# Expert block: the first two row groups of tile 0 moved ahead of the steady loop on VectorE, ScalarE and TensorE

A Trainium2 kernel in raw Bass, reviewed for correctness before it was run.

## The reference

~~~python
import numpy as np
import jax
import jax.numpy as jnp
def _softmax(x, axis=-1):
    return jax.nn.softmax(x, axis=axis)
def _gelu(x):
    return jax.nn.gelu(x, approximate=True)
def _silu(x):
    return jax.nn.silu(x)
def _sigmoid(x):
    return jax.nn.sigmoid(x)
def _layernorm(x, axis=-1, eps=1e-05):
    m = jnp.mean(x, axis=axis, keepdims=True)
    v = jnp.var(x, axis=axis, keepdims=True)
    return (x - m) / jnp.sqrt(v + eps)
def _scatter_add(tgt, idx, src, axis=0):
    return tgt.at[idx].add(src)
def _segment_sum(src, seg, n):
    return jax.ops.segment_sum(src, seg, n)
kernel_name = 'mk_xattn_ffn_d1_seqx_r2_be86ed'
def setup_inputs(seed: int=0):
    np.random.seed(seed)
    _w = jnp.asarray
    def _rec_inputs():
        import jax
        import jax.numpy as jnp
        _rk = jax.random.key(seed)
        x = 7.22e-05 + 1 * jax.random.normal(jax.random.fold_in(_rk, 1), (2, 2048, 512), jnp.float32)
        _lenS = 2048 - jax.random.randint(jax.random.fold_in(_rk, 7), (2,), 0, max(1, 2048 // 4) + 1, jnp.int32)
        _lenS2 = 77 - jax.random.randint(jax.random.fold_in(_rk, 8), (2,), 0, max(1, 77 // 4) + 1, jnp.int32)
        _ctx_1024P = jax.random.normal(jax.random.fold_in(_rk, 11), (2, 16, 512), jnp.float32)
        _ctx_1024c = jax.random.dirichlet(jax.random.fold_in(_rk, 511), 0.3 * jnp.ones((16,), jnp.float32), (2, 77))
        _ctx_1024t = jnp.einsum('bsk,bkd->bsd', _ctx_1024c, _ctx_1024P)
        _ctx_1024t = _ctx_1024t * jax.lax.rsqrt(jnp.mean(jnp.square(_ctx_1024t)) + 1e-12) * 0.953939
        ctx_1024 = 4.13588e-05 + 0.999923 * (_ctx_1024t + 0.3 * jax.random.normal(jax.random.fold_in(_rk, 611), (2, 77, 512), jnp.float32))
        _validS = jnp.arange(2048)[None, :] < _lenS[:, None]
        _validS2 = jnp.arange(77)[None, :] < _lenS2[:, None]
        _causal = jnp.tril(jnp.ones((2048, 2048), dtype=bool))
        mask_Bx1x1xS2_ff1 = jnp.where(jnp.ones((2, 1, 1, 77), dtype=bool), 1.0, 0.0).astype(jnp.float32)
        return (x, ctx_1024, mask_Bx1x1xS2_ff1)
    x, ctx_1024, mask_Bx1x1xS2_ff1 = _rec_inputs()
    def _L0_xattn_setup():
        import jax, jax.numpy as jnp
        import numpy as np
        B, S, D, H = (4, 1024, 512, 16)
        HD = D // H
        key = jax.random.key(seed)
        ks = jax.random.split(key, 11)
        scale = 1.0 / np.sqrt(D)
        inp = {'query': jax.random.normal(ks[0], (B, S, D), jnp.float32), 'key': jax.random.normal(ks[1], (B, S, D), jnp.float32), 'value': jax.random.normal(ks[2], (B, S, D), jnp.float32), 'mask': jnp.ones((B, 1, 1, S), jnp.float32), 'wq': jax.random.normal(ks[3], (D, D), jnp.float32) * scale, 'bq': jnp.zeros((D,), jnp.float32), 'wk': jax.random.normal(ks[4], (D, D), jnp.float32) * scale, 'bk': jnp.zeros((D,), jnp.float32), 'wv': jax.random.normal(ks[5], (D, D), jnp.float32) * scale, 'bv': jnp.zeros((D,), jnp.float32), 'wo': jax.random.normal(ks[6], (D, D), jnp.float32) * scale, 'bo': jnp.zeros((D,), jnp.float32)}
        return inp
    _L0_xattn_all = _L0_xattn_setup()
    _L0_xattn_in = {k: v for k, v in _L0_xattn_all.items() if k in ('wq', 'bq', 'wk', 'bk', 'wv', 'bv', 'wo', 'bo')}
    del _L0_xattn_all
    def _L0_ffn_setup():
        import jax, jax.numpy as jnp
        import numpy as np
        H = 8
        KD = 128
        TOPK = 8
        NUM_KEYS = 128
        N_EXPERTS = NUM_KEYS * NUM_KEYS
        N_DIM = 512
        BN_EPS = 1e-05
        def gelu_new(x):
            c = jnp.sqrt(jnp.asarray(2.0 / jnp.pi, x.dtype))
            return 0.5 * x * (1.0 + jnp.tanh(c * (x + 0.044715 * x * x * x)))
        key = jax.random.key(seed)
        ks = jax.random.split(key, 5)
        b, s = (2, 512)
        x = jax.random.normal(ks[0], (b, s, N_DIM), dtype=jnp.float32)
        w_q = jax.random.normal(ks[1], (N_DIM, 2 * H * KD), dtype=jnp.float32) * 0.02
        bn_gamma = jnp.ones((2 * H * KD,), dtype=jnp.float32)
        bn_beta = jnp.zeros((2 * H * KD,), dtype=jnp.float32)
        keys = jax.random.normal(ks[2], (H, NUM_KEYS, 2, KD), dtype=jnp.float32) * 0.02
        down_embed = jax.random.normal(ks[3], (N_EXPERTS, N_DIM), dtype=jnp.float32) * 0.02
        up_embed = jax.random.normal(ks[4], (N_EXPERTS, N_DIM), dtype=jnp.float32) * 0.02
        return {'x': x, 'w_q': w_q, 'bn_gamma': bn_gamma, 'bn_beta': bn_beta, 'keys': keys, 'down_embed': down_embed, 'up_embed': up_embed}
    _L0_ffn_all = _L0_ffn_setup()
    _L0_ffn_in = {k: v for k, v in _L0_ffn_all.items() if k in ('w_q', 'bn_gamma', 'bn_beta', 'keys', 'down_embed', 'up_embed')}
    del _L0_ffn_all
    return {'x': x, 'ctx_1024': ctx_1024, 'mask_Bx1x1xS2_ff1': mask_Bx1x1xS2_ff1, 'L0_xattn_wq': _L0_xattn_in['wq'], 'L0_xattn_bq': _L0_xattn_in['bq'], 'L0_xattn_wk': _L0_xattn_in['wk'], 'L0_xattn_bk': _L0_xattn_in['bk'], 'L0_xattn_wv': _L0_xattn_in['wv'], 'L0_xattn_bv': _L0_xattn_in['bv'], 'L0_xattn_wo': _L0_xattn_in['wo'], 'L0_xattn_bo': _L0_xattn_in['bo'], 'L0_ffn_w_q': _L0_ffn_in['w_q'], 'L0_ffn_bn_gamma': _L0_ffn_in['bn_gamma'], 'L0_ffn_bn_beta': _L0_ffn_in['bn_beta'], 'L0_ffn_keys': _L0_ffn_in['keys'], 'L0_ffn_down_embed': _L0_ffn_in['down_embed'], 'L0_ffn_up_embed': _L0_ffn_in['up_embed']}
def reference(x, ctx_1024, mask_Bx1x1xS2_ff1, L0_xattn_wq, L0_xattn_bq, L0_xattn_wk, L0_xattn_bk, L0_xattn_wv, L0_xattn_bv, L0_xattn_wo, L0_xattn_bo, L0_ffn_w_q, L0_ffn_bn_gamma, L0_ffn_bn_beta, L0_ffn_keys, L0_ffn_down_embed, L0_ffn_up_embed):
    import jax
    import jax.numpy as jnp
    def _L0_xattn_ref(query, key, value, mask, wq, bq, wk, bk, wv, bv, wo, bo):
        import jax, jax.numpy as jnp
        import numpy as np
        B, S, D, H = (4, 1024, 512, 16)
        HD = D // H
        b = query.shape[0]
        q = query @ wq + bq
        k = key @ wk + bk
        v = value @ wv + bv
        def split_heads(x):
            return x.reshape(b, -1, H, HD).transpose(0, 2, 1, 3)
        q, k, v = (split_heads(q), split_heads(k), split_heads(v))
        score = jnp.einsum('bhqd,bhkd->bhqk', q, k) / jnp.sqrt(jnp.float32(HD))
        score = score + (1.0 - mask) * -1000000000.0
        alpha = jax.nn.softmax(score, axis=-1)
        context = jnp.einsum('bhqk,bhkd->bhqd', alpha, v)
        context = context.transpose(0, 2, 1, 3).reshape(b, -1, D)
        return context @ wo + bo
    def _L0_ffn_ref(x, w_q, bn_gamma, bn_beta, keys, down_embed, up_embed):
        import jax, jax.numpy as jnp
        import numpy as np
        H = 8
        KD = 128
        TOPK = 8
        NUM_KEYS = 128
        N_EXPERTS = NUM_KEYS * NUM_KEYS
        N_DIM = 512
        BN_EPS = 1e-05
        def gelu_new(x):
            c = jnp.sqrt(jnp.asarray(2.0 / jnp.pi, x.dtype))
            return 0.5 * x * (1.0 + jnp.tanh(c * (x + 0.044715 * x * x * x)))
        b, n, d = x.shape
        q = jnp.einsum('bnd,de->bne', x, w_q)
        mean = jnp.mean(q, axis=(0, 1))
        var = jnp.var(q, axis=(0, 1))
        q = (q - mean) * jax.lax.rsqrt(var + BN_EPS) * bn_gamma + bn_beta
        q = q.reshape(b, n, 2, H, KD).transpose(2, 0, 1, 3, 4)
        sim = jnp.einsum('pbnhd,hkpd->pbnhk', q, keys)
        sx, ix = jax.lax.top_k(sim[0], TOPK)
        sy, iy = jax.lax.top_k(sim[1], TOPK)
        all_scores = (sx[..., :, None] + sy[..., None, :]).reshape(b, n, H, TOPK * TOPK)
        all_indices = (ix[..., :, None] * NUM_KEYS + iy[..., None, :]).reshape(b, n, H, TOPK * TOPK)
        scores, pk = jax.lax.top_k(all_scores, TOPK)
        indices = jnp.take_along_axis(all_indices, pk, axis=-1)
        wd = down_embed[indices]
        wu = up_embed[indices]
        h = jnp.einsum('bnd,bnhkd->bnhk', x, wd)
        h = gelu_new(h)
        h = jax.nn.softmax(scores, axis=-1) * h
        out = jnp.einsum('bnhk,bnhkd->bnd', h, wu)
        return out
    x = x + _L0_xattn_ref(_layernorm(x, axis=-1), ctx_1024, ctx_1024, mask_Bx1x1xS2_ff1, L0_xattn_wq, L0_xattn_bq, L0_xattn_wk, L0_xattn_bk, L0_xattn_wv, L0_xattn_bv, L0_xattn_wo, L0_xattn_bo)
    x = x + _L0_ffn_ref(_layernorm(x, axis=-1), L0_ffn_w_q, L0_ffn_bn_gamma, L0_ffn_bn_beta, L0_ffn_keys, L0_ffn_down_embed, L0_ffn_up_embed)
    return x
_drawn_inputs = setup_inputs
def setup_inputs(seed=0):
    import zlib
    import numpy as np
    out = dict(_drawn_inputs(seed))
    spreads = {'L0_xattn_bq': (0.0, 0.349),
     'L0_xattn_bk': (0.0, 0.8),
     'L0_xattn_bv': (0.0, 0.1),
     'L0_xattn_bo': (0.0, 0.1),
     'L0_ffn_bn_gamma': (1.0, 0.6),
     'L0_ffn_bn_beta': (0.0, 0.8)}
    factors = {'L0_ffn_w_q': 8.0, 'L0_ffn_keys': 8.0, 'L0_ffn_down_embed': 8.0, 'L0_ffn_up_embed': 8.0}
    for name, (base, spread) in spreads.items():
        noise = np.random.default_rng([zlib.crc32(name.encode()), seed]).standard_normal(out[name].shape)
        drawn = base * np.exp(spread * noise) if base else spread * noise
        out[name] = jnp.asarray(drawn.astype(out[name].dtype))
    for name, factor in factors.items():
        out[name] = (out[name] * factor).astype(out[name].dtype)
    return out
~~~

## The kernel before

This version passed the check below.

Parts that the change does not touch are left out, as marked.

~~~python
import math
from contextlib import ExitStack
import concourse.bass as bass
from concourse import mybir
F32 = mybir.dt.float32
BF16 = mybir.dt.bfloat16
U32 = mybir.dt.uint32
ALU = mybir.AluOpType
ACT = mybir.ActivationFunctionType
AX = mybir.AxisListType
P = 128
B, S, D = 2, 2048, 512
SK, H = 77, 16
HD = D // H
NT = B * S // P
TPB = S // P
KC = D // P
G = 4
GK = G * SK
PH, NK, TOP = 8, 128, 8
NM = 2 * PH
QD = NM * P
NPICK = PH * TOP
LN_EPS = 1e-5
BN_EPS = 1e-5
QSCALE = float(HD) ** -0.5
NCH = -(-H * SK // P)
CH = 3
FIRST_HEAD = [min(c * P // SK, H - CH) for c in range(NCH)]
VW = CH * HD
CHUNK_GROUPS = [range(c, min(c + 4, NCH)) for c in range(0, NCH, 4)]
NG = len(CHUNK_GROUPS)
SLOTS = 32
HALF = TOP // 2
HALVES = NPICK // HALF
GROUPS = SLOTS // HALF + 1
RING = 4
def xattn_peer(nc, x, x_T, ctxT, mask, wq, bq, wk, bk, wv, bv, v_keep, wo, bo,
# ... lines 39 to 41 left out
    with ExitStack() as persistent:
        def maker(stack, block=""):
            def sb(name, shape, dt=F32):
                return stack.enter_context(nc.sbuf_tensor(block + name, shape, dt))
            def ps(name, shape, dt=F32):
                return stack.enter_context(nc.psum_tensor(block + name, shape, dt))
            def sem(name):
                return stack.enter_context(nc.semaphore(block + name))
# ... lines 50 to 78 left out
        with ExitStack() as own:
            attention_block(nc, maker(own, "attention_"), banks, xsum, inv_tokens, x_v, x_T, ctxT, mask,
                            wq, bq, wk, bk, wv, bv, v_keep, wo, bo, x2_dram, w_q, w_qT, attn_w, k_sb,
                            v_pack, qT, ident, ones, minus_half, x2_all, mean_var2, rstd2, wq2, wq2T, w_in)
        with ExitStack() as own:
            expert_block(nc, maker(own, "expert_"), banks, table, x2_dram, out_v, keysT, gammaT, betaT,
                         rows, wq2, wq2T, cov, mu_row, junk, q_norm, amat, bias_row, ones,
                         ident, minus_half, mean_var2, rstd2, w_in)
def attention_block(nc, make, banks, xsum, inv_tokens, x_v, x_T, ctxT, mask, wq, bq, wk, bk, wv, bv,
                    v_keep, wo, bo, x2_dram, w_q, w_qT, attn_w, k_sb, v_pack, qT, ident, ones, minus_half,
                    x2_all, mean_var2, rstd2, wq2, wq2T, w_in):
    sb, ps, sem = make
# ... lines 91 to 95 left out
    def early(parts, tiles, shape):
        first = [next(late) for _ in range(tiles)][0]
        n = math.prod(shape)
        names = " ".join("abc"[:len(shape)])
        return x2_all[0:parts, first * D:first * D + n]\
            .rearrange(f"p ({names}) -> p {names}", **dict(zip("abc", shape)))
    ctx_sb = early(P, 2, [KC, B * SK])
# ... lines 103 to 126 left out
    Q_BANK, PROBT_BANK, ATT_BANK, OUT_BANK = 0, 4, 6, 7
    att_ps = banks[:, ATT_BANK, :].rearrange("p (c n) -> p c n", c=KC)
    out_ps = banks[:, OUT_BANK, :]
    V_BANK, K_BANK = 1, 4
    PACK_BANKS = (3, 1, 2, 4)
# ... lines 132 to 140 left out
    names = """ident_zero ident_made centre_made repeat_made bq_spread mask_made k_made k_biased
        mean_made centred bias_done bias_kept v_made v_biased packed pack_kept
        stats_done stats_aggr stats_eps rstd_done q_done qT_done score_done masked max_done exp_done
        sum_done rsum_done normed pad_made probT_turned probT_done att_part attT_done wo_done xr_bias
# ... lines 145 to 149 left out
    def by_row(tile):
        view = tile.rearrange("p (g r) k -> p r g k", r=G)
        return [view[:, r] for r in range(G)]
    def score_bank(first, r):
        return banks[:, first + r, 0:KC * SK].rearrange("p (g k) -> p g k", g=KC)
    with nc.Block() as block:
        @block.sync
# ... lines 157 to 199 left out
        def _(pool):
# ... lines 201 to 214 left out
            def norm_x2(b):
# ... lines 216 to 222 left out
                pool.tensor_tensor(xsum, xsum, x2, ALU.add).then_inc(ev["xsum_done"], 1)
            pool.memset(ident[:, :], 0.0).then_inc(ev["ident_zero"], 1)
            pool.memset(minus_half[:, :], -0.5)
            pool.memset(ones[:, :], 1.0)
            pool.memset(centre[:, :], QSCALE / D).then_inc(ev["centre_made"], 1)
            pool.wait_ge(ev["ident_zero"], 1)
            pool.affine_select(out=ident[:, :], in_=ident[:, :], compare_op=ALU.not_equal, fill=1.0,
                               base=0, pattern=[[-1, P]], channel_multiplier=1)\
                .then_inc(ev["ident_made"], 1)
# ... lines 232 to 247 left out
        def _(dve):
# ... lines 249 to 256 left out
            def keep_bias(b):
# ... lines 258 to 260 left out
                for r in range(G):
                    dve.scalar_tensor_tensor(out=to[r], in0=score_bank(K_BANK, r), scalar=QSCALE, in1=mb,
                                             op0=ALU.mult, op1=ALU.add).then_inc(ev["bias_kept"], 1)
            def mask_scores(t):
                b = t // TPB
                to, bias = by_row(prob[:, t % 2]), by_row(score_bias[b])
                dve.wait_ge(ev["score_done"], t + 1)
                dve.wait_ge(ev["rstd_done"], t + 1)
                dve.wait_ge(ev["bias_kept"], (b + 1) * G)
                wait(dve, "probT_turned", (t - 1) * NG)
                for r in range(G):
# ... lines 272 to 289 left out
            def residual(b):
                x2 = x2_all[:, b * D:(b + 1) * D]
                dve.wait_ge(ev["wo_done"], b + 1)
                dve.wait_ge(ev["xr_bias"], b + 1)
                dve.tensor_tensor(x2, out_ps, x_t[:, b % X_RING, :], ALU.add).then_inc(ev["x2_done"], 1)
                dve.wait_ge(ev["x2_done"], b + 1)
                dve.bn_stats(stats2[:, b % 2, :], x2).then_inc(ev["stats2_done"], 1)
# ... lines 297 to 318 left out
            dve.wait_ge(ev["ident_made"], 1)
            dve.tensor_copy(repeat[:, :, :], ident[0:SK, 0:SK].unsqueeze(1).to_broadcast([SK, 3, SK]))\
               .then_inc(ev["repeat_made"], 1)
            dve.wait_ge(bq_in, 16)
# ... lines 323 to 356 left out
        def _(act):
            def copy_qT(t):
                act.wait_ge(ev["q_done"], t + 1)
                wait(act, "score_done", t)
                act.activation(qT[:, :, :], banks[:, Q_BANK, :].rearrange("p (c n) -> p c n", c=KC),
                               ACT.Copy).then_inc(ev["qT_done"], 1)
            def exps(t, heads):
                for h in heads:
# ... lines 365 to 368 left out
            def copy_probT(b, r):
                act.wait_ge(ev["probT_turned"], b * NG + r + 1)
                wait(act, "att_part", (b - 1) * NG + r + 1)
                n = len(CHUNK_GROUPS[r]) * P
                act.activation(probT[:, r, 0:n], banks[:, PROBT_BANK + r % 2, 0:n], ACT.Copy)\
                   .then_inc(ev["probT_done"], 1)
            def copy_attT(b):
                act.wait_ge(ev["att_part"], (b + 1) * NG)
                wait(act, "wo_done", b)
                act.activation(attT[:, :, :], att_ps, ACT.Copy).then_inc(ev["attT_done"], 1)
            act.dma_start(bk_sb[:, :], bk).then_inc(bk_in, 16)
            act.dma_start(bq_sb[:, :], bq).then_inc(bq_in, 16)
# ... lines 381 to 405 left out
        def _(pe):
            def scores_of(first, queries, b):
                for g in range(KC):
                    for r in range(G):
                        rows = slice(r * HD, (r + 1) * HD)
                        mm = pe.matmul(score_bank(first, r)[:, g, :], queries[rows, g, :],
                                       k_sb[rows, g, b * SK:(b + 1) * SK], start=True, stop=True)
                return mm
# ... lines 414 to 428 left out
            def turn_prob(b, r):
                pe.wait_ge(ev["normed"], 2 * b + (1 if r == 0 else 2))
                wait(pe, "probT_done", b * NG + (r - 1 if r >= 2 else 0))
                for i, c in enumerate(CHUNK_GROUPS[r]):
                    mm = pe.transpose(banks[:, PROBT_BANK + r % 2, i * P:(i + 1) * P],
                                      prob_pad[:, b % 2, c * P:(c + 1) * P], ident[:, :])
                mm.then_inc(ev["probT_turned"], 1)
            def values(b, r):
# ... lines 437 to 439 left out
                pairs = [(c, h) for c in CHUNK_GROUPS[r] for h in range(H)
                         if h * SK < (c + 1) * P and (h + 1) * SK > c * P]
                for c, h in pairs:
                    g, q = divmod(h, G)
# ... lines 444 to 449 left out
            def output(b, cs):
# ... lines 451 to 453 left out
                for c in cs:
                    mm = pe.matmul(out_ps, attT[:, c, :], attn_w[:, 1, c, :],
                                   start=(c == 0), stop=(c == KC - 1))
                if KC - 1 in cs:
# ... lines 458 to 476 left out
            def pack_values():
                pe.wait_ge(ev["repeat_made"], 1)
                tokens = repeat[:, :, :].rearrange("p a k -> p (a k)")
                for i in range(B * NCH):
                    b, c = divmod(i, NCH)
                    first = c * P % SK
                    head0 = FIRST_HEAD[c] * HD
                    at = i % chunks_a_bank * VW
                    if c == 0:
                        pe.wait_ge(ev["v_biased"], B)
                    if PACK_BANKS[i // chunks_a_bank] == K_BANK:
                        pe.wait_ge(ev["bias_kept"], B * G)
                    mm = pe.matmul(banks[:, PACK_BANKS[i // chunks_a_bank], at:at + VW],
                                   tokens[:, first:first + P], v_sb[:, b, head0:head0 + VW],
                                   start=True, stop=True)
                    if i % chunks_a_bank == chunks_a_bank - 1:
# ... lines 493 to 511 left out
            mm.then_inc(ev["mean_made"], 1)
            pe.wait_ge(ev["bias_kept"], G)
            scores_of(K_BANK, bq_wide, 1).then_inc(ev["bias_done"], 1)
            pack_values()
# ... lines 516 to 550 left out
            pe.wait_ge(ev["sums_ready"], 1)
            pe.matmul(out_ps, inv_tokens, xsum, start=True, stop=True)
            second_moments(1)
def expert_block(nc, make, banks, table, x2_dram, out_v, keysT, gammaT, betaT, rows, wq2, wq2T, cov,
                 mu_row, junk, q_norm, amat, bias_row, ones, ident, minus_half, mean_var2, rstd2,
                 w_in):
    sb, ps, sem = make
    X2_RING = 4
    NQ = NM // 4
# ... lines 560 to 565 left out
    offset = sb("offset", [P, NM])
    more_rows = sb("more_rows", [P, HALF, 2 * D])
    keys_sb = more_rows[:, :, :].rearrange("p s n -> p (s n)")[:, 0:QD]
    def four(n):
        g = n % GROUPS
        return more_rows if g == GROUPS - 1 else rows[:, g * HALF:(g + 1) * HALF, :]
    x2_t = sb("x2_t", [P, X2_RING * D])
    xn = sb("xn", [P, D])
    xnT = sb("xnT", [P, 2, KC, P])
    keys_scaled, offset_wide = xnT[:, 1, 0:2], xnT[:, 1, 2:4]
    diag = sb("diag", [P, RING, HALF, P])
    top_s = sb("top_s", [P, NM * TOP])
    top_i = sb("top_i", [P, 2, 2, PH // 2, TOP], U32)
# ... lines 579 to 581 left out
    HP = NPICK // 2
# ... lines 583 to 590 left out
    prob = sb("prob", [P, 2, NPICK])
    hid = sb("hid", [P, RING, HALF])
    act_h = sb("act_h", [P, RING, HALF])
    coef = sb("coef", [P, RING, HALF])
    score_ps = banks[:, 0:2, :]
    turn_ps = banks[:, 2, :].rearrange("p (c n) -> p c n", c=KC)
    bias_ps = banks[:, 3, :]
    out_ps = banks[:, 4:6, :]
    xn_ps = banks[:, 6:8, :]
    y_ps = out_ps
    q_ps = xn_ps
    ident_ps = bias_ps[:, 0:P]
    row_in = [sem(f"row_in{i}") for i in range(GROUPS)]
    asked = sem("asked")
    last_row_in = [sem(f"last_row_in{k}") for k in range(HALF)]
    x2_in = [sem(f"x2_in{i}") for i in range(2)]
    y_out = [sem(f"y_out{i}") for i in range(2)]
    keys_in = sem("keys_in")
    issued = sem("issued")
    ev = {n: sem(n) for n in """xn_done turned xnT_done scored seeded topped early_done shifted
        exp_done idx_done multiplied summed ident_kept gelu_done coef_done diag_done up_done y_done consts yw_done var_done
        mean_done var_eps rs_done scale_made offset_made offset_done raw_done normed scaled bias_done
        bias_kept a_done amat_done flagged offset_wide cov_kept act_kept mu_kept
        squared""".split()}
    def wait(eng, name, count):
        if not isinstance(count, int) or count > 0:
            eng.wait_ge(ev[name], count)
    def ring(t, par, half):
        return (half % 2) * 2 + par
    LAST = NT * HALVES - 1
    def run(step):
        for t in range(NT):
            step(t, t % 2, t // 2, min(3, NT - 1 - t), t == 0)
    with nc.Block() as block:
        @block.sync
        def _(sp):
            sp.dma_start(gamma[:, :], gammaT).then_inc(keys_in, 16)
            sp.dma_start(beta[:, :], betaT).then_inc(keys_in, 16)
            sp.dma_start(keys_sb[:, :], keysT).then_inc(keys_in, 16)
            def load(t, par, half):
                sp.dma_start(x2_t[:, bass.ts(ring(t, par, half), D)], x2_dram[t])\
                  .then_inc(x2_in[par], 16)
            def store(t, par, half):
                wait(sp, "y_done", t + 1)
                sp.dma_start(out_v[t], x2_t[:, bass.ts(ring(t, par, half), D)])\
                  .then_inc(y_out[par], 16)
# ... lines 637 to 643 left out
            with sp.Fori(0, NT // 2 - 2) as half:
                for par in range(2):
                    t = half * 2 + par
                    if par == 0:
                        store_t, store_half = t + 1, half
                    else:
                        store_t, store_half = t + 1, half + 1
                    sp.wait_ge(y_out[par], (half + 1) * 16)
# ... lines 652 to 658 left out
        def _(pool):
            pool.iota(iota_u[:, :], pattern=[[1, TOP]], base=0, channel_multiplier=0)\
                .then_inc(ev["consts"], 1)
            for q in range(NM // 4):
                some = slice(4 * q, 4 * q + 4)
                wait(pool, "var_eps", q + 1)
                pool.tensor_tensor(rs[:, some], var[:, some], minus_half[:, some], ALU.pow)\
                    .then_inc(ev["rs_done"], 1)
            for n in range(NT * HALVES):
                t, j = divmod(n, HALVES)
                if j % (HALVES // 2) == 0:
                    wait(pool, "idx_done", t * 2 + j // (HALVES // 2) + 1)
                if n >= GROUPS:
                    wait(pool, "up_done", n + 1 - GROUPS)
                if n == 6:
                    wait(pool, "amat_done", NM)
                pool.sem_inc(issued, 1)
                for k in range(HALF):
                    at = j * HALF + k
                    if n * HALF + k > 1:
                        pool.wait_ge(asked, n * HALF + k - 1)
                    gather = pool.indirect_dma_start(
                        four(n)[:, k, :], None, table[:, :],
                        bass.IndirectOffsetOnAxis(ap=idx[:, t % 2, at:at + 1], axis=0),
                        engine_sem=asked)
                    if n == LAST:
                        gather.then_inc(last_row_in[k], 16)
                    else:
                        gather.then_inc(row_in[n % GROUPS], 16)
        @block.vector
        def _(dve):
# ... lines 690 to 717 left out
            def query_moments():
# ... lines 719 to 722 left out
                for m in range(NM):
# ... lines 724 to 741 left out
                    if m == 1:
                        norm(0, 0, 0)
                    if m % 4 == 1 and m > 4:
                        fold(m // 4 - 1)
            def normed_into(out, t, par, half):
# ... lines 747 to 756 left out
            HH = PH // 2
# ... lines 758 to 820 left out
            def indices(par, d):
                return dve.scalar_tensor_tensor(out=idx[:, par, d * HP:(d + 1) * HP],
                                                in0=picked[:, 0, :], scalar=float(NK),
                                                in1=picked[:, 1, :], op0=ALU.mult, op1=ALU.add)\
                   .then_inc(ev["idx_done"], 1)
            def products(t, par, j):
                down = four(t * HALVES + j)[:, :, 0:D]
                return dve.tensor_tensor(
                    down, down, xn_ps[:, par, :].unsqueeze(1).to_broadcast([P, HALF, D]), ALU.mult)
            def coefficients(t, par, j):
                wait(dve, "gelu_done", t * HALVES + j + 1)
                dve.tensor_tensor(coef[:, j % RING, :], act_h[:, j % RING, :],
                                  prob[:, par, j * HALF:(j + 1) * HALF], ALU.mult)\
                   .then_inc(ev["coef_done"], 1)
            def diagonals(t, j):
                wait(dve, "coef_done", t * HALVES + j + 1)
                wait(dve, "up_done", t * HALVES + j + 1 - RING)
                dve.tensor_tensor(diag[:, j % RING, :, :],
                                  ident_ps.unsqueeze(1).to_broadcast([P, HALF, P]),
                                  coef[:, j % RING, :].unsqueeze(2).to_broadcast([P, HALF, P]),
                                  ALU.mult).then_inc(ev["diag_done"], 1)
            def finish(t, par, half):
                wait(dve, "up_done", (t + 1) * HALVES)
                x2 = x2_t[:, bass.ts(ring(t, par, half), D)]
                dve.tensor_tensor(x2, out_ps[:, par, :], x2, ALU.add).then_inc(ev["y_done"], 1)
            def step(t, par, half, more, first):
                for j in range(HALVES if more else HALVES - 1):
                    n = t * HALVES + j
                    dve.wait_ge(row_in[n % GROUPS], (n // GROUPS + 1) * 64)
                    made_products = products(t, par, j)
                    if first and j == 0:
                        made_products.then_inc(ev["multiplied"], 1)
                    if j in (4, 6, 11, 14) and more >= 2:
                        wait(dve, "scored", (t + 2) * NQ + (4, 6, 11, 14).index(j) + 1)
                    if j > 0:
                        coefficients(t, par, j - 1)
                    elif not first:
                        coefficients(t - 1, 1 - par, HALVES - 1)
                    if j == 0:
                        if more >= 1:
                            top_places(3)
                    if j == 1:
                        if more >= 1:
                            split_places(0)
                        if not first:
                            indices(par, 1)
                    if j == 2 and more >= 1:
                        pair_sums(1)
                    if j == 3 and more >= 1:
                        mark_places()
                    if j == 4:
# ... lines 872 to 875 left out
                    if j == 5:
                        if more >= 1:
                            keep_marked(0)
                        if not first:
                            finish(t - 1, 1 - par, half + par - 1)
                    if j == 6:
# ... lines 882 to 886 left out
                    if j == 7:
                        if more >= 2:
                            top_places(0)
                        if more >= 1:
                            pick_marked()
                    if j == 8 and more >= 1:
                        split_places(1)
                        norm_again(t + 1, 1 - par, half + par)
                    if j == 9:
                        if more >= 2:
                            top_places(1)
                        if more >= 1:
                            indices(1 - par, 0)
                    if j == 10 and more >= 1:
                        mark_places()
                        exp_sum()
                    if j == 11 and more >= 2:
                        top_values(2)
                        pair_sums(0)
                    if j == 12:
                        if more >= 1:
                            keep_marked(1)
                            exp_inverse()
                        if more >= 3:
                            norm(t + 3, 1 - par, half + par + 1)
                    if j == 13 and more >= 2:
                        pair_best(0)
                    if j == 14 and more >= 2:
                        top_values(3)
                        top_places(2)
                    if j == 15:
                        if more >= 1:
                            pick_marked()
                            weights(1 - par)
                        if more >= 2:
                            pair_places(0)
                    if j > 0:
                        diagonals(t, j - 1)
                    elif not first:
                        diagonals(t - 1, HALVES - 1)
            made = 0
            def now(ins):
                nonlocal made
                ins.then_inc(ev["early_done"], 1)
                made += 1
                wait(dve, "early_done", made)
            def top(t, q):
                wait(dve, "scored", t * NQ + q + 1)
                now(top_values(q))
                top_places(q).then_inc(ev["topped"], 1)
            wait(dve, "consts", 1)
            dve.tensor_copy(iota_f[:, :], iota_u[:, :])
            query_moments()
            norm_queries(0)
            fold(NQ - 1)
            for q in range(1, NQ):
                norm_queries(q)
                top(0, q - 1)
            top(0, NQ - 1)
            wait(dve, "topped", NQ)
            for d in range(2):
                now(pair_sums(d))
                now(pair_best(d))
                now(pair_places(d))
                now(split_places(d))
                now(mark_places())
                now(keep_marked(d))
                now(pick_marked())
                indices(0, d)
            shift_best().then_inc(ev["shifted"], 1)
            norm(1, 1, 0)
            wait(dve, "normed", NM)
            wait(dve, "raw_done", NQ)
            now(norm_again(0, 0, 0))
            wait(dve, "exp_done", 1)
            now(exp_sum())
            now(exp_inverse())
            now(weights(0))
            top(1, 0)
            top(1, 1)
            wait(dve, "topped", NQ + 2)
            now(pair_sums(0))
            now(pair_best(0))
            now(pair_places(0))
            top(1, 2)
            wait(dve, "scored", 2 * NQ)
            now(top_values(3))
            norm(2, 0, 1)
            wait(dve, "ident_kept", 1)
            run(step)
            def last_products(k):
                down = four(LAST)[:, k, 0:D]
                dve.wait_ge(last_row_in[k], 16)
                dve.tensor_tensor(down, down, xn_ps[:, 1, :], ALU.mult).then_inc(ev["multiplied"], 1)
            def last_coefficient(k):
                at = (HALVES - 1) * HALF + k
                dve.wait_ge(ev["gelu_done"], LAST + k + 1)
                dve.tensor_tensor(coef[:, LAST % RING, k:k + 1], act_h[:, LAST % RING, k:k + 1],
                                  prob[:, 1, at:at + 1], ALU.mult).then_inc(ev["coef_done"], 1)
                dve.wait_ge(ev["coef_done"], LAST + k + 1)
                dve.wait_ge(ev["up_done"], LAST + 1 - RING)
                dve.tensor_tensor(diag[:, LAST % RING, k, :], ident_ps,
                                  coef[:, LAST % RING, k:k + 1].to_broadcast([P, P]), ALU.mult)\
                   .then_inc(ev["diag_done"], 1)
            last_products(0)
            coefficients(NT - 1, 1, HALVES - 2)
            diagonals(NT - 1, HALVES - 2)
            last_products(1)
            last_coefficient(0)
# ... lines 996 to 1002 left out
        def _(act):
            def turned(t, par):
                wait(act, "turned", t + 1)
                wait(act, "scored", (t - 1) * NQ)
                act.activation(xnT[:, par], turn_ps[:, :, :], ACT.Copy).then_inc(ev["xnT_done"], 1)
            def seed(q):
                act.activation(score_ps[:, q % 2, :], bias_row[:, q * 512:(q + 1) * 512], ACT.Copy)\
                   .then_inc(ev["seeded"], 1)
            def exponents():
                return act.activation(expo[:, :, :], expo[:, :, :], ACT.Exp)
            def sums_of_products(t, j):
                for k in range(HALF):
                    down = four(t * HALVES + j)[:, k, 0:D]
                    ins = act.activation(down, down, ACT.Copy, accum_out=hid[:, j % RING, k:k + 1])
                ins.then_inc(ev["summed"], 1)
            def step(t, par, half, more, first):
                for j in range(HALVES if more else HALVES - 1):
                    if first and j == 0:
                        wait(act, "multiplied", 1)
                    else:
                        wait(act, "coef_done", t * HALVES + j)
                    sums_of_products(t, j)
                    wait(act, "summed", t * HALVES + j + 1)
                    act.activation(act_h[:, j % RING, :], hid[:, j % RING, :], ACT.Gelu_apprx_tanh)\
                       .then_inc(ev["gelu_done"], 1)
                    if j in (1, 8, 10) and more >= 2:
                        seed((1, 8, 10).index(j) + 1)
                    if j == 15 and more >= 3:
                        seed(0)
                        turned(t + 3, 1 - par)
                    if j == 7 and more >= 1:
                        exponents()
            def keep_moments(j):
                own, beside = slice(j * P, (j + 1) * P), slice((j + 1) * P, D)
                ins = act.activation(cov[:, j, own], banks[:, j, own], ACT.Copy, scale=1.0 / (NT * P))
                if j < KC - 1:
                    ins = act.activation(cov[:, j, beside], banks[:, j, beside], ACT.Copy,
                                         scale=2.0 / (NT * P))
                ins.then_inc(ev["act_kept"], 1)
            keep_moments(0)
            keep_moments(3)
            act.activation(mu_row, banks[:, 7, :], ACT.Copy).then_inc(ev["mu_kept"], 1)
            turned(0, 0)
            def scale_keys(m):
                wait(act, "offset_done", m // 4 + 1)
                wait(act, "a_done", m - 1)
                act.activation(keys_scaled[:, m % 2, :], keys_sb[:, m * P:(m + 1) * P], ACT.Copy,
                               scale=scale[:, m:m + 1]).then_inc(ev["scaled"], 1)
            def widen_offset(m):
                wait(act, "offset_done", m // 4 + 1)
                wait(act, "bias_done", m - 1)
                act.activation(offset_wide[:, m % 2, :], ident[:, :], ACT.Identity, scale=0.0,
                               bias=offset[:, m:m + 1]).then_inc(ev["offset_wide"], 1)
            act.wait_ge(keys_in, 48)
# ... lines 1057 to 1060 left out
            for m in range(NM):
                wait(act, "a_done", m + 1)
                act.activation(amat[:, :, m * P:(m + 1) * P],
                               y_ps[:, m % 2, :].rearrange("p (c n) -> p c n", c=KC), ACT.Copy)\
                   .then_inc(ev["amat_done"], 1)
                if m % 4 == 3:
                    q = m // 4
                    wait(act, "bias_done", m + 1)
                    act.activation(bias_row[:, q * 512:(q + 1) * 512], bias_ps[:, :], ACT.Copy)\
                       .then_inc(ev["bias_kept"], 1)
                if m + 2 < NM:
                    scale_keys(m + 2)
                    widen_offset(m + 2)
            wait(act, "shifted", 1)
            exponents().then_inc(ev["exp_done"], 1)
            turned(1, 1)
            wait(act, "bias_kept", NQ)
            wait(act, "flagged", 2)
            for q in range(NQ):
                wait(act, "topped", NQ + q - 1)
                seed(q)
            wait(act, "topped", NQ + 3)
            seed(0)
            turned(2, 0)
            act.activation(ident_ps, ident[:, :], ACT.Copy).then_inc(ev["ident_kept"], 1)
            run(step)
            for k in range(HALF):
                down = four(LAST)[:, k, 0:D]
                act.wait_ge(ev["multiplied"], k + 2)
                act.activation(down, down, ACT.Copy, accum_out=hid[:, LAST % RING, k:k + 1])\
                   .then_inc(ev["summed"], 1)
                act.wait_ge(ev["summed"], LAST + k + 1)
                act.activation(act_h[:, LAST % RING, k:k + 1], hid[:, LAST % RING, k:k + 1],
                               ACT.Gelu_apprx_tanh).then_inc(ev["gelu_done"], 1)
        @block.tensor
        def _(pe):
            def queries_times_cov():
                pe.wait_ge(w_in, 32 * KC)
                for m in range(NM):
                    wait(pe, "var_done", m - 1)
                    for j in range(KC):
                        if m == 0:
                            if j in (0, 3):
                                wait(pe, "act_kept", 1 + j // 3)
                            else:
                                wait(pe, "cov_kept", j)
                        mm = pe.matmul(y_ps[:, m % 2, j * P:D], wq2[:, j, m * P:(m + 1) * P],
# ... lines 1108 to 1130 left out
            def score_matrix(m):
                wait(pe, "offset_wide", m + 1)
                if m % 4 == 0:
                    wait(pe, "bias_kept", m // 4)
                mm = pe.matmul(bias_ps[:, (m % 4) * P:(m % 4 + 1) * P], offset_wide[:, m % 2, :],
                               keys_sb[:, m * P:(m + 1) * P], start=True, stop=True)
# ... lines 1137 to 1145 left out
            def turn(t):
                wait(pe, "xn_done", t + 1)
                wait(pe, "xnT_done", t)
                for c in range(KC):
                    mm = pe.transpose(turn_ps[:, c, :], xn[:, c * P:(c + 1) * P], ident[:, :])
                mm.then_inc(ev["turned"], 1)
            def flag(q):
                wait(pe, "topped", q + 3)
                pe.matmul(score_ps[:, q, :], ident[:, :], amat[:, 0, 0:512], start=True, stop=True)\
                  .then_inc(ev["flagged"], 1)
            def score(t, par, q, c):
                if c == 0:
                    if q == 0:
                        wait(pe, "xnT_done", t + 1)
                    wait(pe, "seeded", (t - 1) * NQ + q + 1)
                mm = pe.matmul(score_ps[:, q % 2, :], xnT[:, par, c, :],
                               amat[:, c, q * 512:(q + 1) * 512], start=False, stop=(c == KC - 1),
                               skip_group_check=True)
                if c == KC - 1:
                    mm.then_inc(ev["scored"], 1)
            def step(t, par, half, more, first):
                chunk_at = {0: 0, 2: 1, 8: 2, 11: 3}
                for j in range(HALVES if more else HALVES - 1):
                    if j == 14 and more >= 3:
                        turn(t + 3)
                    if more >= 2:
                        for c in range(2):
                            if j in chunk_at:
                                score(t + 2, par, chunk_at[j], c)
                            if j - 1 in chunk_at:
                                score(t + 2, par, chunk_at[j - 1], 2 + c)
                    if j == 0:
                        wait(pe, "y_done", t - 1)
                    wait(pe, "diag_done", t * HALVES + j + 1)
                    for k in range(HALF):
                        mm = pe.matmul(out_ps[:, par, :], diag[:, j % RING, k, :],
                                       four(t * HALVES + j)[:, k, D:2 * D],
                                       start=(j == 0 and k == 0),
                                       stop=(j == HALVES - 1 and k == HALF - 1))
                    mm.then_inc(ev["up_done"], 1)
            queries_times_cov()
            wait(pe, "mu_kept", 1)
            turn(0)
            for q in range(NQ):
                raw_queries(q)
                if q > 0:
                    first_scores(q - 1)
            first_scores(NQ - 1)
            for m in range(NM):
                score_matrix(m)
            wait(pe, "amat_done", NM)
            for q in range(2):
                flag(q)
            turn(1)
            for q in range(NQ):
                for c in range(KC):
                    score(1, 1, q, c)
            turn(2)
            run(step)
            for k in range(HALF):
                pe.wait_ge(ev["diag_done"], LAST + k + 1)
                mm = pe.matmul(out_ps[:, 1, :], diag[:, LAST % RING, k, :], four(LAST)[:, k, D:2 * D],
                               start=False, stop=(k == HALF - 1))
            mm.then_inc(ev["up_done"], 1)
def chunk_columns(np):
    keep = np.zeros((P, NCH, VW), np.float32)
    for c, first in enumerate(FIRST_HEAD):
        for r in range(min(P, H * SK - c * P)):
            h = (c * P + r) // SK - first
            keep[r, c, h * HD:(h + 1) * HD] = 1.0
    return keep
def kernel(x, ctx_1024, mask_Bx1x1xS2_ff1, L0_xattn_wq, L0_xattn_bq, L0_xattn_wk, L0_xattn_bk,
           L0_xattn_wv, L0_xattn_bv, L0_xattn_wo, L0_xattn_bo, L0_ffn_w_q, L0_ffn_bn_gamma,
# ... lines 1219 to 1221 left out
    from concourse.bass_utils import run_bass_kernel_spmd
    a = {k: np.asarray(v) for k, v in locals().items() if isinstance(k, str) and k not in
         ("np", "bacc", "run_bass_kernel_spmd")}
    by_head = lambda v: np.ascontiguousarray(
# ... lines 1226 to 1246 left out
    aps = [nc.dram_tensor(f"in_{n}", v.shape, mybir.dt.from_np(v.dtype), kind="ExternalInput").ap()
           for n, v in arrays.items()]
    x2_dram = nc.dram_tensor("x2_dram", (NT, P, D), F32, kind="Internal").ap()
    out = nc.dram_tensor("out_y", (B, S, D), F32, kind="ExternalOutput").ap()
# ... lines 1251 to 1254 left out
~~~

## The change

The first gathered row groups of tile 0 arrive while the engines are still finishing the setup of the expert block. The change processes `EARLY = 2` groups there: products, sums and GELU, coefficients, diagonals and the accumulating matmuls are interleaved with the scores and top-k of tile 1. The steady loop then skips those two groups for the first tile. To allow this, the identity copy in PSUM is made earlier, the first tile's `seed(1)` moves to `j == EARLY`, and the counts of `multiplied` are shifted.

~~~diff
--- before.py
+++ after.py
@@ -617,8 +617,9 @@
             eng.wait_ge(ev[name], count)
     def ring(t, par, half):
         return (half % 2) * 2 + par
     LAST = NT * HALVES - 1
+    EARLY = 2
     def run(step):
         for t in range(NT):
             step(t, t % 2, t // 2, min(3, NT - 1 - t), t == 0)
     with nc.Block() as block:
@@ -845,15 +846,16 @@
                 dve.tensor_tensor(x2, out_ps[:, par, :], x2, ALU.add).then_inc(ev["y_done"], 1)
             def step(t, par, half, more, first):
                 for j in range(HALVES if more else HALVES - 1):
                     n = t * HALVES + j
-                    dve.wait_ge(row_in[n % GROUPS], (n // GROUPS + 1) * 64)
-                    made_products = products(t, par, j)
-                    if first and j == 0:
-                        made_products.then_inc(ev["multiplied"], 1)
+                    if n >= EARLY:
+                        dve.wait_ge(row_in[n % GROUPS], (n // GROUPS + 1) * 64)
+                        made_products = products(t, par, j)
+                        if n == EARLY:
+                            made_products.then_inc(ev["multiplied"], 1)
                     if j in (4, 6, 11, 14) and more >= 2:
                         wait(dve, "scored", (t + 2) * NQ + (4, 6, 11, 14).index(j) + 1)
-                    if j > 0:
+                    if j > (EARLY if first else 0):
                         coefficients(t, par, j - 1)
                     elif not first:
                         coefficients(t - 1, 1 - par, HALVES - 1)
                     if j == 0:
@@ -919,9 +921,9 @@
                             pick_marked()
                             weights(1 - par)
                         if more >= 2:
                             pair_places(0)
-                    if j > 0:
+                    if j > (EARLY if first else 0):
                         diagonals(t, j - 1)
                     elif not first:
                         diagonals(t - 1, HALVES - 1)
             made = 0
@@ -957,13 +959,21 @@
             norm(1, 1, 0)
             wait(dve, "normed", NM)
             wait(dve, "raw_done", NQ)
             now(norm_again(0, 0, 0))
+            for j in range(EARLY):
+                dve.wait_ge(row_in[j], 64)
+                products(0, 0, j).then_inc(ev["multiplied"], 1)
             wait(dve, "exp_done", 1)
             now(exp_sum())
             now(exp_inverse())
             now(weights(0))
+            dve.wait_ge(ev["ident_kept"], 1)
+            coefficients(0, 0, 0)
+            diagonals(0, 0)
             top(1, 0)
+            coefficients(0, 0, 1)
+            diagonals(0, 1)
             top(1, 1)
             wait(dve, "topped", NQ + 2)
             now(pair_sums(0))
             now(pair_best(0))
@@ -971,9 +981,8 @@
             top(1, 2)
             wait(dve, "scored", 2 * NQ)
             now(top_values(3))
             norm(2, 0, 1)
-            wait(dve, "ident_kept", 1)
             run(step)
             def last_products(k):
                 down = four(LAST)[:, k, 0:D]
                 dve.wait_ge(last_row_in[k], 16)
@@ -1014,20 +1023,25 @@
                 for k in range(HALF):
                     down = four(t * HALVES + j)[:, k, 0:D]
                     ins = act.activation(down, down, ACT.Copy, accum_out=hid[:, j % RING, k:k + 1])
                 ins.then_inc(ev["summed"], 1)
+            def sums_and_gelu(t, j):
+                sums_of_products(t, j)
+                act.wait_ge(ev["summed"], t * HALVES + j + 1)
+                act.activation(act_h[:, j % RING, :], hid[:, j % RING, :], ACT.Gelu_apprx_tanh)\
+                   .then_inc(ev["gelu_done"], 1)
             def step(t, par, half, more, first):
                 for j in range(HALVES if more else HALVES - 1):
-                    if first and j == 0:
-                        wait(act, "multiplied", 1)
+                    if first and j < EARLY:
+                        continue
+                    if first and j == EARLY:
+                        act.wait_ge(ev["multiplied"], EARLY + 1)
                     else:
-                        wait(act, "coef_done", t * HALVES + j)
-                    sums_of_products(t, j)
-                    wait(act, "summed", t * HALVES + j + 1)
-                    act.activation(act_h[:, j % RING, :], hid[:, j % RING, :], ACT.Gelu_apprx_tanh)\
-                       .then_inc(ev["gelu_done"], 1)
-                    if j in (1, 8, 10) and more >= 2:
-                        seed((1, 8, 10).index(j) + 1)
+                        act.wait_ge(ev["coef_done"], t * HALVES + j)
+                    sums_and_gelu(t, j)
+                    seeds_at = (EARLY if first else 1, 8, 10)
+                    if j in seeds_at and more >= 2:
+                        seed(seeds_at.index(j) + 1)
                     if j == 15 and more >= 3:
                         seed(0)
                         turned(t + 3, 1 - par)
                     if j == 7 and more >= 1:
@@ -1072,22 +1086,25 @@
                     scale_keys(m + 2)
                     widen_offset(m + 2)
             wait(act, "shifted", 1)
             exponents().then_inc(ev["exp_done"], 1)
+            wait(act, "bias_kept", NQ)
+            act.activation(ident_ps, ident[:, :], ACT.Copy).then_inc(ev["ident_kept"], 1)
             turned(1, 1)
-            wait(act, "bias_kept", NQ)
             wait(act, "flagged", 2)
             for q in range(NQ):
                 wait(act, "topped", NQ + q - 1)
                 seed(q)
+                if q >= 1 and q - 1 < EARLY:
+                    act.wait_ge(ev["multiplied"], q)
+                    sums_and_gelu(0, q - 1)
             wait(act, "topped", NQ + 3)
             seed(0)
             turned(2, 0)
-            act.activation(ident_ps, ident[:, :], ACT.Copy).then_inc(ev["ident_kept"], 1)
             run(step)
             for k in range(HALF):
                 down = four(LAST)[:, k, 0:D]
-                act.wait_ge(ev["multiplied"], k + 2)
+                act.wait_ge(ev["multiplied"], EARLY + k + 2)
                 act.activation(down, down, ACT.Copy, accum_out=hid[:, LAST % RING, k:k + 1])\
                    .then_inc(ev["summed"], 1)
                 act.wait_ge(ev["summed"], LAST + k + 1)
                 act.activation(act_h[:, LAST % RING, k:k + 1], hid[:, LAST % RING, k:k + 1],
@@ -1162,8 +1179,18 @@
                                amat[:, c, q * 512:(q + 1) * 512], start=False, stop=(c == KC - 1),
                                skip_group_check=True)
                 if c == KC - 1:
                     mm.then_inc(ev["scored"], 1)
+            def rows_up(t, par, j):
+                if j == 0:
+                    wait(pe, "y_done", t - 1)
+                pe.wait_ge(ev["diag_done"], t * HALVES + j + 1)
+                for k in range(HALF):
+                    mm = pe.matmul(out_ps[:, par, :], diag[:, j % RING, k, :],
+                                   four(t * HALVES + j)[:, k, D:2 * D],
+                                   start=(j == 0 and k == 0),
+                                   stop=(j == HALVES - 1 and k == HALF - 1))
+                mm.then_inc(ev["up_done"], 1)
             def step(t, par, half, more, first):
                 chunk_at = {0: 0, 2: 1, 8: 2, 11: 3}
                 for j in range(HALVES if more else HALVES - 1):
                     if j == 14 and more >= 3:
@@ -1173,17 +1200,10 @@
                             if j in chunk_at:
                                 score(t + 2, par, chunk_at[j], c)
                             if j - 1 in chunk_at:
                                 score(t + 2, par, chunk_at[j - 1], 2 + c)
-                    if j == 0:
-                        wait(pe, "y_done", t - 1)
-                    wait(pe, "diag_done", t * HALVES + j + 1)
-                    for k in range(HALF):
-                        mm = pe.matmul(out_ps[:, par, :], diag[:, j % RING, k, :],
-                                       four(t * HALVES + j)[:, k, D:2 * D],
-                                       start=(j == 0 and k == 0),
-                                       stop=(j == HALVES - 1 and k == HALF - 1))
-                    mm.then_inc(ev["up_done"], 1)
+                    if not first or j >= EARLY:
+                        rows_up(t, par, j)
             queries_times_cov()
             wait(pe, "mu_kept", 1)
             turn(0)
             for q in range(NQ):
@@ -1199,8 +1219,10 @@
             turn(1)
             for q in range(NQ):
                 for c in range(KC):
                     score(1, 1, q, c)
+                if q >= 1 and q - 1 < EARLY:
+                    rows_up(0, 0, q - 1)
             turn(2)
             run(step)
             for k in range(HALF):
                 pe.wait_ge(ev["diag_done"], LAST + k + 1)
~~~

## The check

The check is the build for the chip, then a run in the instruction-level simulator with its race detector on. The run must end, and the outputs must be finite and agree with the reference within bounds. The ways it can end:

A. it passes
B. a data race: two accesses to the same memory (SBUF, PSUM or DRAM) that nothing orders, a PSUM bank conflict among them
C. a semaphore race: a wait that different increments can meet, or an increment or clear that is not ordered with a wait and can change what the wait sees
D. deadlock or hang: instructions wait on each other for ever, whether the build finds the cycle, the simulator stops, or the run times out
E. NaN or inf turns up in an output or on the way
F. wrong values: finite, but they differ from the reference by more than the check allows
G. a read of memory that was never written or still holds another tile's data, or an access out of bounds
H. the build refuses the kernel: no space, an operand or instruction that the hardware rules do not allow, or a check of the builder such as low-precision accumulation
I. the chip stops the program with an error

## The review, before the run

**Counts of `multiplied`.** VectorE raises it twice in the early loop, once at `n == EARLY`, and four times in `last_products`, for a total of 7. ScalarE waits for 1 and 2 (`act.wait_ge(ev["multiplied"], q)`), then 3, then `EARLY + k + 2` = 4..7. These match.

**Other counts.** Groups 0 and 1 each raise `summed`, `gelu_done`, `coef_done`, `diag_done` and `up_done` once in the prologue. The first-tile step skips exactly those groups: ScalarE through `continue`, TensorE through `j >= EARLY`, and VectorE through `n >= EARLY` and `j > EARLY`. At j=3 VectorE does `coefficients(2)`, giving `coef_done` 3, which ScalarE awaits for j=3. `products(3)` precedes that instruction, so the wait still covers the products.

**Cycle search in the prologue.**
- VectorE's products need `row_in[0]` and `row_in[1]`. The Pool issues those gathers after `idx_done` 1, ahead of its `amat_done` wait at n=6.
- `ident_kept` needs only `shifted` and ScalarE's own `bias_kept`.
- `coefficients(0,0,0)` needs `gelu_done` 1. ScalarE reaches it after `seed(1)`, which needs `topped` 4 and `flagged` 2; both precede any new work.
- TensorE's `rows_up(0,0,0)` follows `score(1,1,1)` and needs `diag_done` 1. VectorE gives that before `top(1,0)`.
- `seed(2)` needs `topped` 5, then `scored` 5, and TensorE's q=0 scores are already issued.
- `gelu_done` 2 follows `seed(2)`, and VectorE asks for it after `top(1,0)`.
- `seed(3)` needs `topped` 6, then `scored` 6, which is issued before `rows_up(0,0,0)`.

No loop closes.

**PSUM banks.**
- Bank 4: `y_ps = out_ps`. ScalarE's last read of it is covered by TensorE's `wait(pe, "amat_done", NM)`. The score matmuls use banks 0 and 1 and `turn(2)` uses bank 2, so nothing clears the open accumulation. `start` is set only on j=0, k=0.
- Bank 3: the identity copy now follows `wait(act, "bias_kept", NQ)`, and the last `bias_done` was awaited. VectorE reads it after `ident_kept`.
- Bank 6: `now(norm_again(0, 0, 0))` finishes before the products read it, and `raw_done` NQ has cleared the queries.

**`seed(1)` for tile 2.** It overwrites bank 1, which `top_places(3)` reads at j=0. ScalarE now seeds after `multiplied` 3. `products(2)` comes after `top_places(3)` in VectorE's order, so the read is finished. At j=1 this would not hold; the move to `EARLY` covers it. TensorE at j=2 waits for this seed before `rows_up(2)`, but the seed does not depend on that matmul.

**Least trusted place: the first tile's j=0..3 on VectorE.** The top-k pieces depend on each other two trips apart, and the visible waits on `coef_done` in `diagonals` supply much of that ordering. The Trainium skill (VectorE: DVE Perf Modes) says program order alone does not make a read after write safe. The first three trips now have no such wait.
- `split_places(0)` at j=1 feeds `mark_places()` at j=3. `coefficients(2)` stands before `mark_places` and waits for `gelu_done` 3. That follows `multiplied` 3, raised by `products(2)` after `split_places(0)`. Ordered.
- `pair_sums(1)` at j=2 is followed by `coefficients(2)`, and `diagonals(2)` waits for `coef_done` 3 before trip 4. Ordered.
- `pair_sums(1)` itself reads top values already closed by `now`, and `split_places(0)` reads `pair_places(0)`, also closed by `now`.

**Buffers in flight.** `hid`, `act_h`, `coef` and `diag` have four slots; groups 0..3 take fresh ones, and later waits are unchanged. Gather n=9 reuses group 0 only after `up_done` 1. `prob` is closed by `now(weights(0))`.

**Shapes and numerics.** The instructions are the same on the same operands, only moved. The remaining risk is an alias in the left-out allocations.

A 87%, B 6%, C 1%, D 3%, E 0.5%, F 1.5%, G 0.5%, H 0.5%, I 0%.

Forecast: A

## The result

The version passed the check. It also gave the right result on a Trainium2 chip.

## Which parts matter

Each of these was run through the same check:

- the change without its part at lines 1166 to 1203 (from `def step(t, par, half, more, first):`) of the kernel before: passed the check

## Why

Two versions were run: the full change passed the check and gave the right result on a Trainium2 chip. A version without the TensorE part also passed, leaving groups 0 and 1 to the first trips of TensorE's `step`. So the early `rows_up` calls are not needed for correctness. The rest is read from the code.

**Prologue order.** The four-way exchange closes no cycle.
- VectorE raises `multiplied` to 1 and 2, then stands at `coefficients(0, 0, 0)`, which needs `gelu_done` 1.
- ScalarE gives that after `seed(1)`, which needs `topped` 4. VectorE raised that before its early products.
- VectorE then makes `diagonals(0, 0)`. TensorE stands at `rows_up(0, 0, 0)`, after the scores of q=0 and q=1, so `scored` 5 and 6 do not depend on that matmul.
- `top(1, 0)` raises `topped` to 5 and frees `seed(2)`. After it ScalarE gives `gelu_done` 2, which VectorE's `coefficients(0, 0, 1)` needs.
- `top(1, 1)` raises `topped` to 6 and frees `seed(3)`.

One slip would have been to put `coefficients(0, 0, 1)` before `top(1, 0)`. VectorE would wait for `gelu_done` 2, ScalarE would stand earlier at `topped` 5, and only `top(1, 0)`, later on VectorE, raises it. That would hang (not run).

**`seed(1)` of tile 2.** This seed overwrites score bank 1, which still holds scores of tile 1 that VectorE handles at `top_places(3)` in trip j=0. In the kernel before, the seed at j=1 stood behind `coef_done` 1, raised in VectorE's trip 1. Now `coef_done` 1 and 2 are raised in the prologue and no longer show that trip 0 is over. `seeds_at = (EARLY if first else 1, 8, 10)` places the seed behind `act.wait_ge(ev["multiplied"], EARLY + 1)`. `products(0, 0, 2)` raises that count after `top_places(3)` in VectorE's stream.

With the old j=1, the `continue` would skip the seed altogether. TensorE at j=2 waits for `seeded` 6, having seen four prologue seeds and one `seed(0)`. VectorE then stops at j=6 on `scored` 10, and ScalarE stops at j=6 on `coef_done` 6, before its j=8 seed. That too would hang (not run).

**Counts of `multiplied`.** Two come from the prologue, one from `if n == EARLY`, and four from `last_products`. ScalarE's final waits are `EARLY + k + 2`, that is 4 to 7. With the old `k + 2`, the first two waits would already be met by 3, and ScalarE could read a row of the last group before its product was written (not run).

**PSUM.** `ident_ps` lies in bank 3, which `score_matrix` used. The copy moved up, but `wait(act, "bias_kept", NQ)` moved with it and stands before it. In bank 4, `y_ps` and `out_ps` share space, and `wait(pe, "amat_done", NM)` precedes the prologue matmuls. The accumulation stays open across the prologue and the loop. The Trainium skill (PSUM) says a first matmul clears the written-bits of its own bank only. The visible TensorE work in between lies in banks 0, 1 and 2.

**Row buffers.** The gather for n=9 reuses group 0 only after `wait(pool, "up_done", n + 1 - GROUPS)`, so the prologue wait of 64 on `row_in[0]` can be met only by the first four gathers.

**Not settled.** The one part-left-out run removed only TensorE's early work. No run tests the moved seed, the shifted counts or the moved identity copy separately. The bodies of `top_values`, `split_places`, `weights` and others are left out, so their buffers are taken on the strength of the race detector's pass.

## On a chip

The version gave the right result on a Trainium2 chip, so what a simulator pass would leave open, namely real engine timing, is answered for that one result only. The Trainium skill (VectorE: DVE Perf Modes) states that a same-engine read after write can be stale on silicon without a semaphore, and trips 1 and 2 of the first tile no longer have the waits of `coefficients` and `diagonals`. Nothing shown says how often the chip run was repeated.

## The review in hindsight

The forecast was right. The step that decided it was the cycle search in the prologue, worked with real counts: "`seed(2)` needs `topped` 5, then `scored` 5, and TensorE's q=0 scores are already issued." Together with the sum of 7 for `multiplied`, it closed two places where the change could have failed.

The review also found the less visible point, that `seed(1)` of tile 2 had lost its old cover and regained it through `multiplied` 3.

One statement there stops short. "At j=1 this would not hold" is true of a seed issued that early. Under `if first and j < EARLY: continue` a seed left at j=1 would not be issued, so tracing `seeded` 6 gives a hang instead. The forecast does not depend on it.

## What to carry to other kernels

When the first trips of a steady loop are moved into a prologue, list every side job and every wait that lived in those trips. A count that is now raised earlier may no longer prove what it used to prove, so each reader of that count needs its cover found again. Work the prologue through engine by engine with real semaphore values, and recount shared semaphores to their last wait at the end of the kernel.
